# A change to a kernel

A Trainium2 kernel in raw Bass. Each change is traced through the code before it is run; then its result is given, and at the end why.

## The inputs

From the reference program:

~~~python
kernel_name = 'mk_prb_d2_jaxref_r8_1ff470'
~~~

The reference program's inputs, by name, type and shape:

~~~text
L0_attn_x: float32 [32, 256, 128]
L0_attn_Wq: float32 [128, 128]
L0_attn_bq: float32 [128]
L0_attn_Wk: float32 [128, 128]
L0_attn_bk: float32 [128]
L0_attn_Wv: float32 [128, 128]
L0_attn_bv: float32 [128]
L0_attn_Wo: float32 [128, 128]
L0_attn_bo: float32 [128]
L0_attn_g: float32 [16]
L0_attn_Wg1: float32 [64, 128]
L0_attn_bg1: float32 [64]
L0_attn_Wg2: float32 [16, 64]
L0_attn_bg2: float32 [16]
L0_ffn_Wr1: float32 [128, 32]
L0_ffn_br1: float32 [32]
L0_ffn_Wr2: float32 [32, 8]
L0_ffn_br2: float32 [8]
L0_ffn_Ws1: float32 [128, 512]
L0_ffn_bs1: float32 [512]
L0_ffn_Ws2: float32 [512, 128]
L0_ffn_bs2: float32 [128]
L0_ffn_We1: float32 [8, 128, 512]
L0_ffn_be1: float32 [8, 512]
L0_ffn_We2: float32 [8, 512, 128]
L0_ffn_be2: float32 [8, 128]
L1_attn_A_re: float32 [128, 64]
L1_attn_A_im: float32 [128, 64]
L1_attn_log_dt: float32 [128]
L1_attn_C_re: float32 [128, 64]
L1_attn_C_im: float32 [128, 64]
L1_attn_D: float32 [128]
L1_attn_W_out: float32 [128, 256]
L1_attn_b_out: float32 [256]
L1_attn_gamma: float32 [128]
L1_attn_beta: float32 [128]
L1_ffn_attn_nw: float32 [128]
L1_ffn_attn_nb: float32 [128]
L1_ffn_wg: float32 [128, 8]
L1_ffn_inter_w: float32 [8, 128, 512]
L1_ffn_inter_b: float32 [8, 512]
L1_ffn_output_w: float32 [8, 512, 128]
L1_ffn_output_b: float32 [8, 128]
L1_ffn_res_inter_w: float32 [128, 512]
L1_ffn_res_inter_b: float32 [512]
L1_ffn_res_output_w: float32 [512, 128]
L1_ffn_res_output_b: float32 [128]
L1_ffn_res_coef: float32 [128, 2]
~~~

## The kernel

This version passes the check below. Parts that the changes do not touch are left out, as marked.

~~~python
from contextlib import ExitStack, contextmanager
import numpy as np
import concourse.bass as bass
from concourse import mybir
F32 = mybir.dt.float32
F16 = mybir.dt.float16
ALU = mybir.AluOpType
ACT = mybir.ActivationFunctionType
AX = mybir.AxisListType
P = 128
B, T, D = 32, 256, 128
TOKENS = B * T
TILES = TOKENS // P
H, DK = 16, 8
HG = 64
E = 8
EA = E + 1
INTER = 512
KI = INTER // P
# ... lines 20 to 22 left out
GROUP = 4
GROUPS = TILES // GROUP
GN = GROUP * P
# ... lines 26 to 28 left out
LOW = 16
CH = 8
LEAD = 3
KPAD = P + T
WCOLS = E + 2
LOT = 256
# ... lines 35 to 40 stand in the diff
P_OUT = P_BIAS + KI
PACK = P_OUT + D
ROW_ID, ROW_DW, ROW_W2, ROW_E1 = D, D + 1, D + 2, D + 3
ROW = D + 4
# ... lines 45 to 49 left out
C_ID, C_TRI, C_JREV, C_LAG, C_MASK = 0, 128, 256, 264, 296
# ... lines 51 to 56 left out
R_END = R_BO + D
class Chain:
    def __init__(self, engine, sem, first=0):
        self.engine, self.sem, self.first, self.n = engine, sem, first, 0
# ... lines 61 to 65 left out
    def link(self, instruction):
        self.did(instruction)
        self.settle()
@contextmanager
def stage(nc, prefix, names):
    sems = {n: nc.alloc_semaphore(prefix + n) for n in names}
    with nc.Block() as block:
        yield sems, block
    nc.clear_and_free_semaphores(list(sems.values()))
    nc.all_engine_barrier()
def wait_from(engine, sem, value):
    if isinstance(value, int) and value <= 0:
        return
    engine.wait_ge(sem, value)
def staggered(engine, steps, count=GROUPS, buffers=2):
# ... lines 81 to 93 left out
def build(nc, a, out):
    with ExitStack() as ctx:
        def sb(name, shape, dt=F32):
            return ctx.enter_context(nc.sbuf_tensor(name, shape, dt))
        ps = ctx.enter_context(nc.psum_tensor("ps", [P, 8, 512], F32))
        stream = sb("stream", [P, TILES, D])
        xT = sb("xT", [P, TOKENS])
        cst = sb("cst", [P, C_END])
        rows = sb("rows", [P, R_END])
# ... lines 103 to 109 left out
        slots = sb("slots", [P, 2, TILES], mybir.dt.int32)
        table = sb("table", [P, LOTS[0]])
        table_int = sb("table_int", [P, LOTS[0]], mybir.dt.int32)
        slot_dram = [nc.dram_tensor(f"slots{i}", [(LOTS[i] * LOT + i * TOKENS), ROW], F32).ap() for i in range(2)]
        y_dram = [nc.dram_tensor(f"y{i}", [3 * TOKENS + LOTS[i] * LOT, D], F32).ap() for i in range(2)]
        kernel_dram = nc.dram_tensor("conv_kernel", [P, KPAD], F32).ap()
        ident = cst[:, C_ID:C_ID + P]
        m = dict(ps=ps, stream=stream, xT=xT, cst=cst, rows=rows, ident=ident, ident16=ident16,
                 weights=weights, power=power, post=post, kernel_dram=kernel_dram, rowbuf=rowbuf,
                 slots=slots, table=table, table_int=table_int, slot_dram=slot_dram, y_dram=y_dram,
                 xn=rowbuf[:, :, 0:D], ratio=ratio, pack0=pack0)
        m["blank"] = sb("blank", [P, BLANK, ROW])
        m["zero"] = sb("zero", [P, P])
        for name in ("cleared", "blanked", "kernel_stored", "toeplitz0", "toeplitz1", "toeplitz2"):
            m[name] = ctx.enter_context(nc.semaphore(name))
        m["packs_loaded"] = ctx.enter_context(nc.semaphore("packs_loaded"))
# ... lines 126 to 132 stand in the diff
        attention(nc, a, m)
        grouped(nc, a, m, 0)
# ... lines 135 to 144 stand in the diff
    C1 = 6.28125
    C2 = float(np.float32(np.round((TWO_PI - C1) * 2 ** 20) / 2 ** 20))
    C3 = float(np.float32(TWO_PI - C1 - C2))
    L2 = 2 * LOW
    QUADS = L2 // 4
# ... lines 150 to 153 left out
    with ExitStack() as ctx:
        def sb(name, shape, dt=F32):
            return ctx.enter_context(nc.sbuf_tensor(name, shape, dt))
# ... lines 157 to 170 left out
        bias = sb("b_router", [HG + R1, 1])
# ... lines 172 to 175 left out
        zero, blank, xn = m["zero"], m["blank"], m["xn"]
        sem, block = ctx.enter_context(stage(nc, "k_",
            ("s4_loaded", "cst_loaded", "rows_loaded", "w_loaded", "dt", "args", "expo", "sine", "pair", "pick",
                "dcol", "turned_pair", "copied", "product", "product_out", "zeroed", "cleaned", "blank", "chain",
                "ones", "power", "moments", "rstd", "xn_ready", "turned", "xT_ready", "hidden_ready", "relu_ready",
                "gelu_done", "logits") + tuple(f"x{i}" for i in range(LOADS))))
        are, aim, cre, cim = (s4[:, NS * i:NS * (i + 1)] for i in range(4))
        log_dt, skip = s4[:, 4 * NS:4 * NS + 1], s4[:, 4 * NS + 1:4 * NS + 2]
        per_load = TILES // LOADS
        tiles = lambda g: slice(g * GROUP, g * GROUP + GROUP)
        columns = lambda g: slice(g * GN, g * GN + GN)
        def store_kernel(sp):
            sp.wait_ge(sem["product_out"], ROUNDS)
            for h in range(8):
                own = slice(LOW * h, LOW * h + LOW)
                sp.dma_start(m["kernel_dram"][h::8, 0:T].rearrange("g (i j) -> i g j", j=LOW),
                                 product[own, :, own]).then_inc(m["kernel_stored"], 16)
        @block.sync
        def _(sp):
            sp.dma_start(s4[:, :], a["s4"]).then_inc(sem["s4_loaded"], 16)
            for i in range(LOADS):
                some = slice(i * per_load, (i + 1) * per_load)
                sp.dma_start(stream[:, some, :], a["x"].rearrange("(t p) d -> p t d", p=P)[:, some, :])\
                  .then_inc(sem[f"x{i}"], 16)
            sp.wait_ge(sem["blank"], 1)
            rows = BLANK * P
            for i, k in BLANK_CHUNKS:
                if (i, k) == (1, 0):
# ... lines 204 to 211 stand in the diff
        def _(pool):
# ... lines 213 to 219 stand in the diff
            pool.memset(zero[:, :], 0.0).then_inc(sem["zeroed"], 1)
            pool.wait_ge(sem["zeroed"], 1)
# ... lines 222 to 233 left out
        def _(act):
# ... lines 235 to 238 left out
            act.dma_start(m["rows"][:, :], a["rows"]).then_inc(sem["rows_loaded"], 16)
# ... lines 240 to 260 left out
                act.wait_ge(sem["turned"], g + 1)
# ... lines 262 to 264 left out
                act.wait_ge(sem["hidden_ready"], g + 1)
# ... lines 266 to 368 left out
            def normalise(g):
                u = g % 2
                dve.wait_ge(sem["rstd"], g + 1)
                for k in range(GROUP):
                    ins = ts(xn[:, g * GROUP + k, :], stream[:, g * GROUP + k, :], mv[:, u, k, 0:1],
                             rstd[:, u, k:k + 1], ALU.subtract, ALU.mult)
                ins.then_inc(sem["xn_ready"], 1)
# ... lines 376 to 420 left out
                ins.then_inc(sem["turned"], 1)
# ... lines 422 to 427 left out
                  .then_inc(sem["hidden_ready"], 1)
# ... lines 429 to 469 left out
    ps, cst = m["ps"], m["cst"]
    logits = ps[:, 4, :].rearrange("p (t e) -> p t e", e=E)
    with ExitStack() as ctx:
        def sb(name, shape, dt=F32):
            return ctx.enter_context(nc.sbuf_tensor(name, shape, dt))
# ... lines 475 to 482 left out
        before = sb("before2", [P, E, TILES])
        lots = sb("lots", [P, 4, E])
        reached = sb("reached", [P, LOTS[0], E])
        sem, block = ctx.enter_context(stage(nc, "t_",
            ("loaded", "args", "expo", "gate", "gated", "mask", "counts", "chain")))
        jrev = cst[:, C_JREV:C_JREV + E].unsqueeze(1).broadcast_to([P, TILES, E])
        @block.sync
        def _(sp):
            sp.dma_start(wg2[:, :], a["wg2"]).then_inc(sem["loaded"], 16)
            sp.dma_start(gb[:, :], a["gate_bias"]).then_inc(sem["loaded"], 16)
        @block.tensor
        def _(pe):
            pe.wait_ge(sem["loaded"], 32)
            pe.matmul(ps[:, 0, 0:B], wg2[:, :], m["hsum"][:, :], start=True, stop=True).then_inc(sem["gate"], 1)
            count(pe, m, sem, chosen, ones, (1, 2))
        @block.scalar
        def _(act):
            act.wait_ge(sem["loaded"], 32)
            act.wait_ge(sem["gate"], 1)
            act.activation(m["gate"][:, :], ps[:, 0, 0:B], ACT.Sigmoid, bias=gb[:, 0:1], scale=1.0 / T)
            act.activation(gs[:, :], gb[:, 1:2], ACT.Sigmoid).then_inc(sem["gated"], 1)
            act.wait_ge(sem["args"], 1)
            act.activation(z[:, :, :], z[:, :, :], ACT.Exp).then_inc(sem["expo"], 1)
            act.wait_ge(sem["args"], 2)
            act.activation(v[2][:, :], v[2][:, :], ACT.Exp, scale=0.5).then_inc(sem["expo"], 1)
# ... lines 508 to 542 left out
                c.link(dve.tensor_copy(m["slots"][:, choice, :], v[4][:, :]))
# ... lines 544 to 549 left out
def attention(nc, a, m):
    ps, stream, xT, ident, ident16 = m["ps"], m["stream"], m["xT"], m["ident"], m["ident16"]
    QUADS = H // 4
    OUT0, IN, PV, OUT1 = 4, 5, 6, 7
    with ExitStack() as ctx:
        def sb(name, shape, dt=F32):
            return ctx.enter_context(nc.sbuf_tensor(name, shape, dt))
# ... lines 557 to 567 left out
        on = sb("on", [P, 2, D])
        onT = sb("onT", [P, T])
        sem, block = ctx.enter_context(stage(nc, "a_",
            ("loaded", "v_zero", "v_ready", "qk_projected", "qk_ready", "v_projected", "v_taken", "squared", "summed",
                "norms", "normal", "highs", "stacked", "q_turned", "k_turned", "q_taken", "k_taken", "scores",
                "probs", "pv", "oT_ready", "out_turned", "rsum", "on_ready", "on_turned", "onT_ready", "mixed", "added",
                "scattered")))
# ... lines 575 to 579 left out
        def _(sp):
            sp.dma_start(wqkv[:, :], a["wqkv"]).then_inc(sem["loaded"], 16)
            sp.dma_start(wo[:, :], a["wo"]).then_inc(sem["loaded"], 16)
            sp.dma_start(m["packs"][:, :, :], a["experts0"][:, 0:E, :]).then_inc(m["packs_loaded"], 16)
            sp.dma_start(m["pack0"][:, :], a["experts0"][:, E, :]).then_inc(m["pack0_loaded"], 16)
# ... lines 585 to 653 left out
                    pe.wait_ge(sem["added"], b)
# ... lines 655 to 703 left out
            pe.wait_ge(sem["loaded"], 32)
# ... lines 705 to 707 left out
        def _(act):
            def exponent(b, p):
# ... lines 710 to 712 left out
                act.activation(probs[:, p % 4, :, :, :].rearrange("p j k t -> p j (k t)"),
                               ps[:, 2 * (p % 2):2 * (p % 2) + 2, :], ACT.Exp,
                               scale=DK ** -0.5).then_inc(sem["probs"], 1)
# ... lines 716 to 728 left out
        @block.gpsimd
        def _(pool):
# ... lines 731 to 737 stand in the diff
                    scatter(b, n)
            pool.wait_ge(sem["scattered"], 16 * 2 * TILES)
        @block.vector
        def _(dve):
            rows = m["rows"]
            def take_out(b, half):
                dve.wait_ge(sem["pv"], b * QUADS + 2 * half + 2)
                if b:
                    dve.wait_ge(sem["out_turned"], b)
                dve.tensor_copy(oT[:, 2 * half:2 * half + 2, :], ps[:, PV, :].rearrange(
                    "p (g t) -> p g t", t=T)).then_inc(sem["oT_ready"], 1)
# ... lines 749 to 767 left out
                                  AX.X, ALU.add).then_inc(sem["summed"], 1)
            def roots(b):
                dve.wait_ge(sem["summed"], b + 1)
# ... lines 771 to 813 left out
            def gate(b):
                dve.wait_ge(sem["on_turned"], b + 1)
                dve.tensor_scalar(onT[:, :], ps[:, OUT0, 0:T], m["gate"][:, b:b + 1], None, ALU.mult)\
                   .then_inc(sem["onT_ready"], 1)
            def add(b):
                dve.wait_ge(sem["mixed"], b + 1)
                s = stream[:, 2 * b:2 * b + 2, :]
                dve.tensor_tensor(s, s, ps[:, OUT1, 0:T].rearrange("p (t d) -> p t d", d=D), ALU.add)\
                   .then_inc(sem["added"], 1)
# ... lines 823 to 857 left out
    pe.matmul(m["ps"][:, banks[1], :], ones[:, :], flat, start=True, stop=True).then_inc(sem["counts"], 1)
# ... lines 859 to 861 left out
        ins = dve.tensor_tensor_scan(before[:, e, :], ones[:, 0:TILES], totals[:, e, :], 0.0, ALU.mult, ALU.add)
# ... lines 863 to 868 left out
    where = m["slots"][:, choice, tile:tile + 1]
    return pool.indirect_dma_start(m["slot_dram"][layer], bass.IndirectOffsetOnAxis(ap=where, axis=0),
                                   m["rowbuf"][:, tile, :], None)
def grouped(nc, a, m, layer):
    ps, ident = m["ps"], m["ident"]
    lots = LOTS[layer]
    act_func = (ACT.Silu, ACT.Gelu_apprx_tanh)[layer]
    HALVES = LOT // P
    with ExitStack() as ctx:
        def sb(name, shape, dt=F32):
            return ctx.enter_context(nc.sbuf_tensor(f"{name}_{layer}", shape, dt))
        packs = m["packs"]
        own = sb("own", [P, UNROLL, PACK])
        nwb = sb("nwb_g", [P, 2])
        rows = sb("slot_rows", [P, UNROLL, HALVES, ROW])
        xs = sb("slot_x", [P, 2, LOT])
        hidden = sb("slot_h", [P, 2, KI, LOT])
        first = sb("first", [P, UNROLL, HALVES])
        weight = sb("weight", [P, UNROLL, HALVES])
        where = sb("where", [P, UNROLL, HALVES], mybir.dt.int32)
        y = sb("slot_y", [P, UNROLL, HALVES, D])
        sem, block = ctx.enter_context(stage(nc, f"r{layer}_",
            ["loaded", "own_ready", "turned", "x_ready", "upped", "hidden_ready", "downed",
                "first_ready", "picked", "weight_ready", "biased", "y_ready", "y_seen", "y_free"]
               + [f"rows{j}" for j in range(UNROLL)] + [f"sent{j}" for j in range(UNROLL)]))
        slots = m["slot_dram"][layer][0:lots * LOT, :].rearrange("(t p j) d -> p t (j d)", p=P, j=HALVES)
        @block.sync
        def _(sp):
            sp.dma_start(nwb[:, :], a["nwb"]).then_inc(sem["loaded"], 16)
            with sp.Fori(0, lots // UNROLL) as i:
                for j in range(UNROLL):
                    sp.wait_ge(sem["downed"], i * UNROLL + j + 1)
                    sp.wait_ge(sem["weight_ready"], i * UNROLL + j + 1)
                    sp.dma_start(rows[:, j, :, :].rearrange("p h d -> p (h d)"),
                                 slots[:, bass.ds(i * UNROLL + j, 1), :].rearrange("p t d -> p (t d)"))\
                      .then_inc(sem[f"rows{j}"], 16)
# ... lines 905 to 909 left out
                dve.wait_ge(sem["downed"], t + 1)
# ... lines 911 to 926 left out
                dve.wait_ge(sem["turned"], t + 1)
                dve.wait_ge(sem["upped"], (t + 1) * 2)
# ... lines 929 to 933 left out
                ins.then_inc(sem["x_ready"], 1)
            def put_y(t, j):
                dve.wait_ge(sem["weight_ready"], t + UNROLL + 1)
                dve.wait_ge(sem["downed"], t + UNROLL + 1)
                dve.tensor_tensor(y[:, j, :, :], ps[:, 6 + j % 2, 0:HALVES * D].rearrange("p (h d) -> p h d", d=D),
                                  own[:, j, P_OUT:PACK].unsqueeze(1).broadcast_to([P, HALVES, D]),
                                  ALU.add).then_inc(sem["biased"], 1)
                dve.wait_ge(sem["biased"], t + 1)
                for h in range(HALVES):
                    ins = dve.tensor_scalar(y[:, j, h, :], y[:, j, h, :], weight[:, j, h:h + 1], None, ALU.mult)
                ins.then_inc(sem["y_ready"], 1)
            dve.sem_inc(sem["x_ready"], 2)
            dve.sem_inc(sem["y_ready"], 2)
            dve.sem_inc(sem["weight_ready"], UNROLL)
            dve.wait_ge(sem["loaded"], 16)
# ... lines 949 to 954 left out
                pool.wait_ge(sem["y_ready"], t + 3)
# ... lines 956 to 967 left out
            pe.sem_inc(sem["downed"], UNROLL)
            pe.sem_inc(sem["upped"], 4)
            def turn(t, j):
                pe.wait_ge(sem[f"rows{j}"], rows_loaded(t, j))
                pe.wait_ge(sem["x_ready"], t + 1)
                for h in range(HALVES):
                    ins = pe.transpose(ps[:, 4 + j % 2, P * h:P * h + P], rows[:, j, h, 0:D], ident)
                ins.then_inc(sem["turned"], 1)
            def make_hidden(t, j):
                pe.wait_ge(sem["x_ready"], t + 3)
                pe.wait_ge(sem["own_ready"], t + 1)
                pe.wait_ge(sem["hidden_ready"], t + 1)
# ... lines 980 to 983 left out
                        ins.then_inc(sem["upped"], 1)
            def make_out(t, j):
                pe.wait_ge(sem["hidden_ready"], t + 3)
                pe.wait_ge(sem["y_ready"], t + 1)
                for h in range(HALVES):
                    for k in range(KI):
                        n = INTER + D * k
                        ins = pe.matmul(ps[:, 6 + j % 2, P * h:P * h + P], hidden[:, j % 2, k, P * h:P * h + P],
                                        own[:, j, n:n + D], start=(k == 0), stop=(k == KI - 1))
                ins.then_inc(sem["downed"], 1)
# ... lines 994 to 1007 left out
def shared0_and_gate1(nc, a, m):
    ps, stream, xT, ident, z = m["ps"], m["stream"], m["xT"], m["ident"], m["xn"]
    pack = m["pack0"]
    BUFFERS = 2
    EARLY = 12
    with ExitStack() as ctx:
        def sb(name, shape, dt=F32):
            return ctx.enter_context(nc.sbuf_tensor(name, shape, dt))
# ... lines 1016 to 1032 left out
        def _(sp):
            sp.dma_start(wg[:, :], a["wg"]).then_inc(sem["loaded"], 16)
            sp.dma_start(nwb[:, :], a["nwb"]).then_inc(sem["loaded"], 16)
            for g in range(GROUPS):
                if g >= BUFFERS:
                    sp.wait_ge(sem["consumed"], g - BUFFERS + 1)
                for c in range(2):
                    sp.dma_start(routed[:, g % BUFFERS, c, :, :], y[c][:, tiles(g), :])\
                      .then_inc(sem[f"routed{g % BUFFERS}"], 16)
            for q in range(LEAD):
                load_toeplitz(sp, m, q)
# ... lines 1044 to 1068 left out
            def make_out(g):
                pe.wait_ge(sem["hidden_ready"], (g + 1) * KI)
                if g:
                    pe.wait_ge(sem["summed"], g)
                for t in range(GROUP):
                    for k in range(KI):
                        n = P_DOWN + D * k
                        ins = pe.matmul(ps[:, 4, P * t:P * t + P], hidden[:, g % 2, k, P * t:P * t + P],
                                        pack[:, n:n + D], start=(k == 0), stop=(k == KI - 1))
                ins.then_inc(sem["downed"], 1)
# ... lines 1079 to 1140 left out
        def _(dve):
            c = Chain(dve, sem["chain"])
            tt, ts = dve.tensor_tensor, dve.tensor_scalar
            def add_routed(g):
                r = routed[:, g % BUFFERS]
                dve.wait_ge(sem[f"routed{g % BUFFERS}"], 32 * (g // BUFFERS + 1))
                c.link(tt(r[:, 0], r[:, 0], r[:, 1], ALU.add))
                tt(stream[:, tiles(g), :], stream[:, tiles(g), :], r[:, 0], ALU.add).then_inc(sem["consumed"], 1)
# ... lines 1149 to 1164 left out
            def add_and_measure(g):
# ... lines 1166 to 1179 left out
                raised, own = spread[:, u, 0, :], spread[:, u, 1, :]
# ... lines 1181 to 1183 left out
                ts(own, own, EPS_NW, None, ALU.add).then_inc(sem["raised"], 1)
# ... lines 1185 to 1188 left out
            add_routed(0)
            for g in range(GROUPS):
                add_and_measure(g)
                if g + 1 < GROUPS:
                    add_routed(g + 1)
# ... lines 1194 to 1227 stand in the diff
    for k in range(GROUP):
        ins = dve.bn_stats(stats[:, k, :], tile_of(source, first + k))
# ... lines 1230 to 1249 left out
    pool.wait_ge(sem["raised"], g + 1)
    pool.tensor_tensor(rstd, rstd, power[:, 0:GROUP], ALU.pow).then_inc(sem["rstd"], 1)
# ... lines 1252 to 1258 stand in the diff
    CHUNKS, QUADS = D // CH, CH // 4
    SHARED_OUT = 3
# ... lines 1261 to 1266 stand in the diff
        hidden = sb("h1", [P, 2, KI, GN])
        result = sb("result1", [P, GROUP, D])
# ... lines 1269 to 1277 stand in the diff
        n = 3 * GROUP * 2 * D
        z = late[:, n:n + 3 * GN].rearrange("p (u k d) -> p u k d", u=3, d=D)
        yT = late[:, n + 3 * GN:n + 5 * GN].rearrange("p (u n) -> p u n", u=2)
        early = lambda i, e: m["y"][:, 512 * i:512 * i + 64 * e].rearrange("p (t e) -> p t e", e=e)
        gates, mask, place, slot = (early(i, E) for i in range(4))
        before = m["y"][:, 2048:2560].rearrange("p (e t) -> p e t", e=E)
        coef = early(5, 2)
# ... lines 1285 to 1292 stand in the diff
                "normal", "scaled", "added", "scattered")))
        tiles = lambda g: slice(g * GROUP, g * GROUP + GROUP)
        @block.sync
# ... lines 1296 to 1306 stand in the diff
                if q >= 2:
                    pool.wait_ge(sem["convolved"], q - 1)
                for t in range(2):
                    ins = pool.tensor_tensor(
                        xc[:, q % 2, :, t, :], z0[:, t::2, q * CH:q * CH + CH].rearrange("p b c -> p c b"),
                        m["ratio"][:, t::2].unsqueeze(1).broadcast_to([P, CH, B]), ALU.mult)
                ins.then_inc(sem["xc_ready"], 1)
            def scatter(first, n):
                pool.wait_ge(sem["slots"], 1)
                for t in range(first, first + n):
                    scatter_tile(pool, m, 1, t, 0).then_inc(sem["scattered"], 16)
# ... lines 1318 to 1322 left out
            def add(g):
                pool.wait_ge(sem["scaled"], g + 1)
                pool.wait_ge(sem["evicted"], g + 1)
                some = stream[:, tiles(g), :]
                pool.tensor_tensor(some, some, z[:, g % 3, :, :], ALU.add).then_inc(sem["added"], 1)
# ... lines 1328 to 1333 left out
            done = 24
            for g in range(GROUPS + 3):
# ... lines 1336 to 1339 left out
                if done < TILES:
                    scatter(done, 3)
                    done += 3
                    if done + 3 > TILES:
# ... lines 1344 to 1349 stand in the diff
                pe.wait_ge(m[f"toeplitz{q % LEAD}"], 16 * (q // LEAD + 1))
                pe.wait_ge(sem["xc_ready"], q + 1)
                if q >= 2:
                    pe.wait_ge(sem["yb_ready"], q - 1)
# ... lines 1354 to 1363 left out
                ins.then_inc(sem["convolved"], 1)
            def turn(q):
                pe.wait_ge(sem["yb_ready"], q + 1)
                if q < 2:
                    pe.wait_ge(sem["slots"], 1)
                else:
                    pe.wait_ge(sem["placed"], q - 1)
                for t in range(2):
                    for k in range(QUADS):
                        first = (t * QUADS + k) * P
                        ins = pe.transpose(ps[:, TURNED[q % 2], first:first + P], yb[:, q % 2, k, P * t:P * t + P],
# ... lines 1375 to 1389 stand in the diff
                for t in range(GROUP):
# ... lines 1391 to 1405 stand in the diff
                if g == 0:
                    pe.wait_ge(sem["placed"], CHUNKS)
# ... lines 1408 to 1412 left out
            def project(g):
                pe.wait_ge(sem["yT_ready"], g + 1)
                if g:
                    pe.wait_ge(sem["biased"], g)
# ... lines 1417 to 1434 left out
            done = 11
            for g in range(GROUPS):
                turn_y(g)
                half(done)
                done += 1
                project(g)
# ... lines 1441 to 1447 stand in the diff
            def take_chunk(q):
                act.wait_ge(sem["convolved"], q + 1)
                if q >= 2:
                    act.wait_ge(sem["turned"], q - 1)
# ... lines 1452 to 1468 stand in the diff
                if g >= 2:
                    act.wait_ge(sem["projected"], g - 1)
                else:
                    act.wait_ge(sem["convolved"], CHUNKS)
                act.activation(yT[:, g % 2, :], ps[:, GLU_TURN[g % 2], :], ACT.Gelu_apprx_tanh)\
                   .then_inc(sem["yT_ready"], 1)
            def gate(g):
                act.wait_ge(sem["biased"], g + 1)
                act.activation(glu[:, g % 3, :, D:2 * D], glu[:, g % 3, :, D:2 * D], ACT.Tanh, scale=0.5)\
                   .then_inc(sem["tanh"], 1)
            def normalise(g):
                u = g % 3
                act.wait_ge(sem["offset"], g + 1)
                if g >= 3:
                    act.wait_ge(sem["added"], g - 2)
                for k in range(GROUP):
                    ins = act.activation(z[:, u, k, :], glu[:, u, k, 0:D], ACT.Identity,
                                         bias=offset[:, u, k:k + 1], scale=rstd[:, u, k:k + 1])
                ins.then_inc(sem["normal"], 1)
            act.wait_ge(sem["args"], 1)
# ... lines 1489 to 1495 stand in the diff
            take_chunk(1)
            for q in range(2, CHUNKS):
                take_chunk(q)
                if q % 2:
# ... lines 1500 to 1523 stand in the diff
            tt, ts, stt = dve.tensor_tensor, dve.tensor_scalar, dve.scalar_tensor_tensor
            wide = lambda t: t.unsqueeze(2).broadcast_to([P, TILES, E])
            def choose():
                jrev = cst[:, C_JREV:C_JREV + E].unsqueeze(1).broadcast_to([P, TILES, E])
# ... lines 1528 to 1555 left out
            def put_chunk(q):
                dve.wait_ge(sem["turned"], q + 1)
# ... lines 1558 to 1561 left out
                ins.then_inc(sem["placed"], 1)
            def evict(g):
                dve.wait_ge(sem["downed"], g + 1)
                if g:
                    dve.wait_ge(sem["evicted"], g)
                tt(result[:, :, :], ps[:, SHARED_OUT, :].rearrange("p (k d) -> p k d", d=D),
                   pack[:, P_OUT:PACK].unsqueeze(1).broadcast_to([P, GROUP, D]), ALU.add).then_inc(sem["summed"], 1)
                dve.wait_ge(sem["summed"], g + 1)
                for k in range(GROUP):
                    t = g * GROUP + k
                    ins = stt(stream[:, t, :], result[:, k, :], weights[:, t, E:E + 1], stream[:, t, :],
# ... lines 1573 to 1582 stand in the diff
                    dve.wait_ge(sem["normal"], g - 2)
                tt(glu[:, g % 3, :, :], ps[:, GLU[0]:GLU[0] + 2, :].rearrange("p k (j d) -> p (k j) d", d=2 * D),
                   rows[:, R_BOUT:R_BOUT + 2 * D].unsqueeze(1).broadcast_to([P, GROUP, 2 * D]), ALU.add)\
                    .then_inc(sem["biased"], 1)
            def gate_and_measure(g):
# ... lines 1588 to 1590 left out
                stt(value, glu[:, u, :, D:2 * D], 1.0, value, ALU.add, ALU.mult).then_inc(sem["gated"], 1)
# ... lines 1592 to 1599 left out
                ts(rstd[:, u, :], mv[:, u, :, 1], 4 * EPS, None, ALU.add).then_inc(sem["raised"], 1)
            def make_offset(g):
                u = g % 3
                dve.wait_ge(sem["rstd"], g + 1)
                c.link(tt(offset[:, u, :], mv[:, u, :, 0], rstd[:, u, :], ALU.mult))
                tt(offset[:, u, :], zeros[:, :], offset[:, u, :], ALU.subtract).then_inc(sem["offset"], 1)
            def scale(g):
                dve.wait_ge(sem["normal"], g + 1)
                tt(z[:, g % 3, :, :], z[:, g % 3, :, :],
                   rows[:, R_GAMMA:R_GAMMA + D].unsqueeze(1).broadcast_to([P, GROUP, D]), ALU.mult)\
# ... lines 1610 to 1616 stand in the diff
                if q % 2:
                    half(3 + q // 2 - 1)
            put_chunk(CHUNKS - 2)
# ... lines 1620 to 1645 stand in the diff
    c[:, C_TRI:C_TRI + P] = np.triu(np.ones((P, P)), 1)
    c[:, C_JREV:C_JREV + E] = E - np.arange(E)
    down = np.arange(LOW)[::-1]
    c[:, C_LAG:C_LAG + 2 * LOW] = np.concatenate([down, LOW * down])
    c[:, C_COUNT:C_COUNT + LOTS[0]] = np.arange(LOTS[0])
# ... lines 1651 to 1654 left out
def arrange(i):
# ... lines 1656 to 1659 left out
    def pack(up, shared_up, down, shared_down, bias, shared_bias, out, shared_out):
# ... lines 1661 to 1688 left out
    return {k: np.ascontiguousarray(v) for k, v in r.items()}
def kernel(**inputs):
    import concourse.bacc as bacc
    from concourse.bass_utils import run_bass_kernel_spmd
# ... lines 1693 to 1699 stand in the diff
~~~

## The check

Each version is built for the chip and then run in the instruction-level simulator with its race detector on. The run must end, and the outputs must be finite and agree with the reference within bounds. A version can fail by a data race, a semaphore race, a deadlock, NaN or inf, wrong values, a read of memory that it has not written, or a refusal by the build. The simulator fills memory that was never written with NaN and refuses most reads of bytes that still belong to an earlier tile.

## Change 1, to the kernel above

~~~diff
--- before.py
+++ after.py
@@ -35,6 +35,7 @@
 LOTS = (2 * TOKENS // LOT + E, TOKENS // LOT)
 UNROLL = 4
 BLANK = 8
+SPARE = 3
 BLANK_CHUNKS = [(i, k) for i in range(2) for k in range(LOTS[i] * LOT // (BLANK * P))]
 P_DOWN = INTER
 P_BIAS = P_DOWN + KI * D
@@ -126,7 +127,7 @@
         m["pack0_loaded"] = ctx.enter_context(nc.semaphore("pack0_loaded"))
         m["hsum"] = sb("hsum", [HG, B])
         m["gate"] = sb("gate", [P, B])
-        head(nc, a, m)
+        head(nc, a, m, out)
         m["packs"] = sb("packs", [P, E, PACK])
         m["y"] = m["packs"][:, :, :].rearrange("p e n -> p (e n)")[:, 0:TILES * D]
         top2(nc, a, m)
@@ -135,10 +136,8 @@
         with ExitStack() as layer:
             m["toeplitz"] = layer.enter_context(nc.sbuf_tensor("toeplitz", [P, LEAD, CH, T], F32))
             shared0_and_gate1(nc, a, m)
-            middle(nc, a, m)
-        grouped(nc, a, m, 1)
-        add_routed(nc, m, out.rearrange("(t p) d -> p t d", p=P))
-def head(nc, a, m):
+            middle(nc, a, m, out)
+def head(nc, a, m, out):
     ps, cst, stream, xT, ident = m["ps"], m["cst"], m["stream"], m["xT"], m["ident"]
     MAGIC = 1.5 * 2.0 ** 23
     TWO_PI = 2 * np.pi
@@ -204,8 +203,9 @@
                     store_kernel(sp)
                 sp.dma_start(m["slot_dram"][i][rows * k:rows * (k + 1), :].rearrange("(p j) d -> p j d", p=P),
                              blank[:, :, :]).then_inc(m["blanked"], 16)
-            for k in range(TOKENS // rows):
-                sp.dma_start(m["y_dram"][1][rows * k:rows * (k + 1), :].rearrange("(p j) d -> p j d", p=P),
+            for k in range(SPARE):
+                first = TOKENS + k * rows
+                sp.dma_start(out[first:first + rows, :].rearrange("(p j) d -> p j d", p=P),
                              blank[:, :, 0:D]).then_inc(m["cleared"], 16)
             sp.wait_ge(m["kernel_stored"], 16 * (1 + 8))
         @block.gpsimd
@@ -213,7 +213,7 @@
             pool.memset(m["power"][:, :], -0.5).then_inc(sem["power"], 1)
             pool.memset(blank[:, :, :], 0.0).then_inc(sem["cleaned"], 1)
             pool.wait_ge(sem["cleaned"], 1)
-            pool.memset(blank[:, :, ROW_E1:ROW], -1.0)
+            pool.memset(blank[:, :, ROW_W2:ROW], -1.0)
             pool.iota(blank[:, :, ROW_ID], pattern=[[1, BLANK]], base=2 * TOKENS, channel_multiplier=BLANK,
                       allow_small_or_imprecise_dtypes=True).then_inc(sem["blank"], 1)
             pool.memset(pick[:, :, :, :], 0.0).then_inc(sem["pick"], 1)
@@ -731,7 +731,7 @@
             def scatter(b, n):
                 pool.wait_ge(sem["probs"], b * PAIRS + 2 * n + 1)
                 scatter_tile(pool, m, 0, 2 * b + n // 2, n % 2).then_inc(sem["scattered"], 16)
-            pool.wait_ge(m["cleared"], 16 * (TOKENS // (BLANK * P)))
+            pool.wait_ge(m["cleared"], 16 * SPARE)
             pool.wait_ge(m["blanked"], 16 * len(BLANK_CHUNKS))
             for b in range(B):
                 for n in range(4):
@@ -1194,34 +1194,6 @@
                 normalise(g)
             take_logits(7, 0, EARLY)
             take_logits(5, EARLY, GROUPS)
-def add_routed(nc, m, out):
-    stream = m["stream"]
-    buffers = 4
-    with ExitStack() as ctx:
-        routed = ctx.enter_context(nc.sbuf_tensor("routed1", [P, buffers, GROUP, D], F32))
-        sem, block = ctx.enter_context(stage(nc, "z_", ["added", "stored"] + [f"routed{u}" for u in range(buffers)]))
-        y = m["y_dram"][1][0:TOKENS, :].rearrange("(t p) d -> p t d", p=P)
-        @block.sync
-        def _(sp):
-            def load(g, u):
-                wait_from(sp, sem["added"], g - buffers + 1)
-                sp.dma_start(routed[:, u, :, :], y[:, bass.ds(g * GROUP, GROUP), :]).then_inc(sem[f"routed{u}"], 16)
-            staggered(sp, [(load, 0)], GROUPS, buffers)
-        @block.vector
-        def _(dve):
-            def add(g, u):
-                dve.wait_ge(sem[f"routed{u}"], g * (16 // buffers) + (16 - 16 // buffers * u))
-                tiles = stream[:, bass.ds(g * GROUP, GROUP), :]
-                dve.tensor_tensor(tiles, tiles, routed[:, u, :, :], ALU.add).then_inc(sem["added"], 1)
-            staggered(dve, [(add, 0)], GROUPS, buffers)
-        @block.scalar
-        def _(act):
-            def store(g, u):
-                act.wait_ge(sem["added"], g + 1)
-                tiles = bass.ds(g * GROUP, GROUP)
-                act.dma_start(out[:, tiles, :], stream[:, tiles, :]).then_inc(sem["stored"], 16)
-            staggered(act, [(store, 0)], GROUPS, buffers)
-            act.wait_ge(sem["stored"], 16 * GROUPS)
 def tile_of(t, k):
     return t[:, bass.ds(k, 1), :].rearrange("p k d -> p (k d)")
 def moments(dve, sem, g, source, first, stats, mv, rstd, post, eps):
@@ -1252,7 +1224,7 @@
 def load_toeplitz(sp, m, q):
     src = bass.AP(m["kernel_dram"].tensor, q * (CH * KPAD), [[1, P], [KPAD, CH], [1, T]])
     sp.dma_start(m["toeplitz"][:, q % LEAD, :, :], src).then_inc(m[f"toeplitz{q % LEAD}"], 16)
-def middle(nc, a, m):
+def middle(nc, a, m, out):
     ps, stream, xT, ident, rows, cst = m["ps"], m["stream"], m["xT"], m["ident"], m["rows"], m["cst"]
     weights, z0, toeplitz, pack = m["weights"], m["xn"], m["toeplitz"], m["pack0"]
     y = m["y"].rearrange("p (t h) -> p t h", h=D)
@@ -1261,6 +1233,10 @@
     CONV, TURNED = (4, 5), (6, 7)
     GLU_TURN, GLU = (4, 7), (5, 6)
     COUNTS = (6, 7)
+    ROW_TURN = (4, 5)
+    ROW_BUFFERS, SENDS = 3, 4
+    ALL = 2 * GROUPS
+    PER = GROUPS // E
     with ExitStack() as ctx:
         def sb(name, shape, dt=F32):
             return ctx.enter_context(nc.sbuf_tensor(name, shape, dt))
@@ -1269,9 +1245,10 @@
         xc = sb("xc", [P, 2, CH, 2, B])
         yb = sb("yb", [P, 2, QUADS, T])
         w_out = sb("w_out", [P, 2 * D])
+        nwb = sb("nwb1", [P, 2])
         stats, mv = sb("stats2", [P, GROUP, 6]), sb("mv2", [P, 3, GROUP, 2])
         rstd, offset = sb("rstd2", [P, 3, GROUP]), sb("offset2", [P, 3, GROUP])
-        zeros = sb("zeros4", [P, GROUP])
+        zeros, place1 = sb("zeros4", [P, GROUP]), sb("place1", [P, GROUP])
         token = cst[:, C_TOKEN:C_TOKEN + TILES]
         late = toeplitz[:, :, :, :].rearrange("p b c t -> p (b c t)")
         glu = late[:, 0:3 * GROUP * 2 * D].rearrange("p (u k d) -> p u k d", u=3, d=2 * D)
@@ -1285,8 +1262,17 @@
         ones = m["y"][:, 3072:3072 + P]
         v = [m["y"][:, 3584 + 64 * i:3584 + 64 * i + 64] for i in range(4)]
         total = m["y"][:, 4096:4096 + E]
+        rows1 = xT[:, 0:ROW_BUFFERS * GROUP * ROW].rearrange("p (u k d) -> p u k d", u=ROW_BUFFERS, d=ROW)
+        n = ROW_BUFFERS * GROUP * ROW
+        xs = xT[:, n:n + 2 * GN].rearrange("p (u n) -> p u n", u=2)
+        n += 2 * GN
+        routed = xT[:, n:n + SENDS * GN].rearrange("p (u k d) -> p u k d", u=SENDS, d=D)
+        where = sb("where1", [P, SENDS, GROUP], mybir.dt.int32)
+        slots = m["slot_dram"][1][0:TOKENS, :].rearrange("(g p k) d -> g p (k d)", p=P, k=GROUP)
+        final = out[0:TOKENS, :].rearrange("(t p) d -> p t d", p=P)
         sem, block = ctx.enter_context(stage(nc, "m_",
-            ("loaded", "xc_ready", "convolved", "yb_ready", "turned", "placed",
+            tuple(f"rows{j}" for j in range(ROW_BUFFERS)) + tuple(f"sent{j}" for j in range(SENDS)) +
+            ("stored", "rows_turned", "x_ready", "y_biased", "y_ready", "loaded", "xc_ready", "convolved", "yb_ready", "turned", "placed",
                 "upped", "hidden_ready", "downed", "summed", "evicted",
                 "args", "expo", "mask", "counts", "chain", "slots", "zeros",
                 "y_turned", "yT_ready", "projected", "biased", "tanh", "gated", "stats", "raised", "rstd", "offset",
@@ -1296,11 +1282,32 @@
         def _(sp):
             sp.dma_start(pack[:, :], a["experts1"][:, E, :]).then_inc(sem["loaded"], 16)
             sp.dma_start(w_out[:, :], a["w_out"]).then_inc(sem["loaded"], 16)
+            sp.dma_start(nwb[:, :], a["nwb"]).then_inc(sem["loaded"], 16)
             for q in range(LEAD, CHUNKS):
                 sp.wait_ge(sem["convolved"], q - LEAD + 1)
                 load_toeplitz(sp, m, q)
+            def store(g):
+                sp.wait_ge(sem["added"], g + 1)
+                sp.dma_start(final[:, tiles(g), :], stream[:, tiles(g), :]).then_inc(sem["stored"], 16)
+            def load_rows(r):
+                if r >= ROW_BUFFERS:
+                    sp.wait_ge(sem["y_ready"], r - ROW_BUFFERS + 1)
+                sp.dma_start(rows1[:, r % ROW_BUFFERS, :, :].rearrange("p k d -> p (k d)"), slots[r, :, :])\
+                  .then_inc(sem[f"rows{r % ROW_BUFFERS}"], 16)
+            for g in range(GROUPS - 6):
+                store(g)
             sp.wait_ge(sem["y_turned"], GROUPS)
-            sp.dma_start(m["packs"][:, :, :], a["experts1"][:, 0:E, :]).then_inc(m["packs_loaded"], 16)
+            for e in range(E):
+                sp.dma_start(m["packs"][:, e, :], a["experts1"][:, e, :]).then_inc(m["packs_loaded"], 16)
+            sp.wait_ge(sem["scattered"], 16 * TILES)
+            sp.wait_ge(sem["upped"], GROUPS // 2 * KI)
+            for r in range(ROW_BUFFERS):
+                load_rows(r)
+            for g in range(GROUPS - 6, GROUPS):
+                store(g)
+            for r in range(ROW_BUFFERS, GROUPS):
+                load_rows(r)
+            sp.wait_ge(sem["stored"], 16 * GROUPS)
         @block.gpsimd
         def _(pool):
             def take_chunk(q):
@@ -1344,6 +1351,15 @@
                         scatter(done, TILES - done)
                         done = TILES
             pool.wait_ge(sem["scattered"], 16 * TILES)
+            pool.wait_ge(sem["stored"], 16 * GROUPS)
+            for r in range(GROUPS):
+                pool.wait_ge(sem["y_ready"], r + 1)
+                for k in range(GROUP):
+                    pool.indirect_dma_start(
+                        out, bass.IndirectOffsetOnAxis(ap=where[:, r % SENDS, k:k + 1], axis=0),
+                        routed[:, r % SENDS, k, :], None, compute_op=ALU.add).then_inc(sem[f"sent{r % SENDS}"], 16)
+            for j in range(SENDS):
+                pool.wait_ge(sem[f"sent{j}"], 16 * GROUP * (GROUPS // SENDS))
         @block.tensor
         def _(pe):
             def convolve(q):
@@ -1375,15 +1391,23 @@
                                            ident)
                 ins.then_inc(sem["turned"], 1)
             def make_hidden(g):
+                r = g - GROUPS
                 if g == 0:
-                    pe.wait_ge(sem["loaded"], 32)
+                    pe.wait_ge(sem["loaded"], 48)
+                if r >= 0:
+                    pe.wait_ge(sem["x_ready"], r + 1)
+                    pe.wait_ge(m["packs_loaded"], 16 + 16 * (r // PER + 1))
+                    own, x = m["packs"][:, r // PER, :], xs[:, r % 2, :]
+                else:
+                    own, x = pack, xT[:, g * GN:g * GN + GN]
                 for k in range(KI):
                     n = g * KI + k
                     if n >= 3:
                         pe.wait_ge(sem["hidden_ready"], n - 2)
-                    pe.matmul(ps[:, n % 3, :], pack[:, P * k:P * k + P], xT[:, g * GN:g * GN + GN],
+                    pe.matmul(ps[:, n % 3, :], own[:, P * k:P * k + P], x,
                               start=True, stop=True).then_inc(sem["upped"], 1)
             def make_out(g):
+                own = m["packs"][:, (g - GROUPS) // PER, :] if g >= GROUPS else pack
                 pe.wait_ge(sem["hidden_ready"], (g + 1) * KI)
                 if g:
                     pe.wait_ge(sem["summed"], g)
@@ -1391,15 +1415,27 @@
                     for k in range(KI):
                         n = P_DOWN + D * k
                         ins = pe.matmul(ps[:, SHARED_OUT, P * t:P * t + P], hidden[:, g % 2, k, P * t:P * t + P],
-                                        pack[:, n:n + D], start=(k == 0), stop=(k == KI - 1))
+                                        own[:, n:n + D], start=(k == 0), stop=(k == KI - 1))
                 ins.then_inc(sem["downed"], 1)
+            def turn_rows(r):
+                pe.wait_ge(sem[f"rows{r % ROW_BUFFERS}"], 16 * (r // ROW_BUFFERS + 1))
+                if r < 2:
+                    pe.wait_ge(sem["biased"], GROUPS)
+                else:
+                    pe.wait_ge(sem["x_ready"], r - 1)
+                for k in range(GROUP):
+                    ins = pe.transpose(ps[:, ROW_TURN[r % 2], P * k:P * k + P],
+                                       rows1[:, r % ROW_BUFFERS, k, 0:D], ident)
+                ins.then_inc(sem["rows_turned"], 1)
             def half(i):
                 if i == 0:
                     make_hidden(0)
-                elif i == 2 * GROUPS - 1:
-                    make_out(GROUPS - 1)
+                elif i == 2 * ALL - 1:
+                    make_out(ALL - 1)
                 elif i % 2:
                     make_hidden((i + 1) // 2)
+                    if GROUPS <= (i + 1) // 2 + 1 < ALL:
+                        turn_rows((i + 1) // 2 + 1 - GROUPS)
                 else:
                     make_out(i // 2 - 1)
             def turn_y(g):
@@ -1441,7 +1477,7 @@
                 if g in (5, 11):
                     half(done)
                     done += 1
-            for i in range(done, 2 * GROUPS):
+            for i in range(done, 2 * ALL):
                 half(i)
         @block.scalar
         def _(act):
@@ -1452,17 +1488,18 @@
                 act.copy(yb[:, q % 2, :, :], ps[:, CONV[q % 2], :].rearrange("p (j t) -> p j t", t=T)[:, :, ::-1])\
                    .then_inc(sem["yb_ready"], 1)
             def activate(g):
+                own = m["packs"][:, (g - GROUPS) // PER, :] if g >= GROUPS else pack
                 if g >= 2:
                     act.wait_ge(sem["downed"], g - 1)
                 for k in range(KI):
                     n = g * KI + k
                     act.wait_ge(sem["upped"], n + 1)
                     act.activation(hidden[:, g % 2, k, :], ps[:, n % 3, :], ACT.Gelu_apprx_tanh,
-                                   bias=pack[:, P_BIAS + k:P_BIAS + k + 1]).then_inc(sem["hidden_ready"], 1)
+                                   bias=own[:, P_BIAS + k:P_BIAS + k + 1]).then_inc(sem["hidden_ready"], 1)
             def half(i):
                 if i == 0:
                     activate(0)
-                elif i % 2 and i < 2 * GROUPS - 1:
+                elif i % 2 and i < 2 * ALL - 1:
                     activate((i + 1) // 2)
             def take_yT(g):
                 act.wait_ge(sem["y_turned"], g + 1)
@@ -1489,7 +1526,7 @@
             act.activation(gates, gates, ACT.Exp).then_inc(sem["expo"], 1)
             act.wait_ge(sem["args"], 2)
             act.activation(coef, coef, ACT.Exp).then_inc(sem["expo"], 1)
-            act.wait_ge(sem["loaded"], 32)
+            act.wait_ge(sem["loaded"], 48)
             take_chunk(0)
             half(0)
             half(1)
@@ -1500,24 +1537,23 @@
                     half(3 + q // 2 - 1)
             half(10)
             done = 11
-            for g in range(GROUPS + 2):
-                if g < GROUPS:
-                    take_yT(g)
-                if 1 <= g <= GROUPS:
+            for g in range(GROUPS):
+                take_yT(g)
+                if g >= 1:
                     gate(g - 1)
-                if g < GROUPS:
-                    half(done)
-                    done += 1
+                half(done)
+                done += 1
                 if g >= 2:
                     normalise(g - 2)
                 if g in (5, 11):
                     half(done)
                     done += 1
-                if g >= GROUPS - 1:
-                    for i in range(2):
-                        if done < 2 * GROUPS:
-                            half(done)
-                            done += 1
+            half(done)
+            gate(GROUPS - 1)
+            normalise(GROUPS - 2)
+            normalise(GROUPS - 1)
+            for i in range(done + 1, 2 * ALL):
+                half(i)
         @block.vector
         def _(dve):
             c = Chain(dve, sem["chain"])
@@ -1573,10 +1609,31 @@
                               ALU.mult, ALU.add)
                 ins.then_inc(sem["evicted"], 1)
             def half(i):
-                if i == 2 * GROUPS - 1:
-                    evict(GROUPS - 1)
-                elif i and i % 2 == 0:
+                if i and i % 2 == 0:
                     evict(i // 2 - 1)
+            def take_rows(r):
+                dve.wait_ge(sem["rows_turned"], r + 1)
+                if r >= 2:
+                    dve.wait_ge(sem["upped"], (GROUPS + r - 1) * KI)
+                if r >= SENDS:
+                    dve.wait_ge(sem[f"sent{r % SENDS}"], 16 * GROUP * (r // SENDS))
+                some = rows1[:, r % ROW_BUFFERS, :, :]
+                area = float(BLANK * P * (r // 2 % SPARE))
+                c.link(stt(place1[:, :], some[:, :, ROW_W2], -area, some[:, :, ROW_ID], ALU.mult, ALU.add))
+                ts(where[:, r % SENDS, :], place1[:, :], -float(TOKENS), None, ALU.add)
+                ts(xs[:, r % 2, :], ps[:, ROW_TURN[r % 2], :], nwb[:, 0:1], nwb[:, 1:2], ALU.mult, ALU.add)\
+                    .then_inc(sem["x_ready"], 1)
+            def put_y(r):
+                dve.wait_ge(sem["downed"], GROUPS + r + 1)
+                some = routed[:, r % SENDS, :, :]
+                tt(some, ps[:, SHARED_OUT, :].rearrange("p (k d) -> p k d", d=D),
+                   m["packs"][:, r // PER, P_OUT:PACK].unsqueeze(1).broadcast_to([P, GROUP, D]), ALU.add)\
+                    .then_inc(sem["summed"], 1)
+                dve.wait_ge(sem["summed"], GROUPS + r + 1)
+                for k in range(GROUP):
+                    ins = ts(routed[:, r % SENDS, k, :], routed[:, r % SENDS, k, :],
+                             rows1[:, r % ROW_BUFFERS, k, ROW_DW:ROW_DW + 1], None, ALU.mult)
+                ins.then_inc(sem["y_ready"], 1)
             def add_bias(g):
                 dve.wait_ge(sem["projected"], g + 1)
                 if g >= 3:
@@ -1610,7 +1667,7 @@
                     .then_inc(sem["scaled"], 1)
             c.did(dve.memset(zeros[:, :], 0.0))
             choose()
-            dve.wait_ge(sem["loaded"], 32)
+            dve.wait_ge(sem["loaded"], 48)
             half(2)
             for q in range(2, CHUNKS):
                 put_chunk(q - 2)
@@ -1620,26 +1677,32 @@
             half(10)
             put_chunk(CHUNKS - 1)
             done = 11
-            for g in range(GROUPS + 3):
+            for g in range(GROUPS):
                 if g >= 3:
                     scale(g - 3)
-                if 1 <= g <= GROUPS:
+                if g >= 1:
                     gate_and_measure(g - 1)
-                if g < GROUPS:
-                    half(done)
-                    done += 1
-                if 1 <= g <= GROUPS:
+                half(done)
+                done += 1
+                if g >= 1:
                     make_offset(g - 1)
-                if g < GROUPS:
-                    add_bias(g)
+                add_bias(g)
                 if g in (5, 11):
                     half(done)
                     done += 1
-                if g >= GROUPS:
-                    for i in range(2):
-                        if done < 2 * GROUPS:
-                            half(done)
-                            done += 1
+            scale(GROUPS - 3)
+            gate_and_measure(GROUPS - 1)
+            make_offset(GROUPS - 1)
+            take_rows(0)
+            evict(GROUPS - 2)
+            scale(GROUPS - 2)
+            scale(GROUPS - 1)
+            take_rows(1)
+            evict(GROUPS - 1)
+            for r in range(GROUPS):
+                if r + 2 < GROUPS:
+                    take_rows(r + 2)
+                put_y(r)
 def constants():
     c = np.zeros((P, C_END), np.float32)
     c[:, C_ID:C_ID + P] = np.eye(P)
@@ -1693,7 +1756,7 @@
     arrays = arrange(inputs)
     nc = bacc.Bacc("TRN2", target_bir_lowering=False, num_devices=1)
     a = {k: nc.dram_tensor("in_" + k, v.shape, F32, kind="ExternalInput").ap() for k, v in arrays.items()}
-    out = nc.dram_tensor("out", (TOKENS, D), F32, kind="ExternalOutput").ap()
+    out = nc.dram_tensor("out", (TOKENS + SPARE * BLANK * P, D), F32, kind="ExternalOutput").ap()
     build(nc, a, out)
     r = run_bass_kernel_spmd(nc, [{"in_" + k: v for k, v in arrays.items()}], core_ids=[0])
-    return np.asarray(r.results[0]["out"]).reshape(B, T, D)
+    return np.asarray(r.results[0]["out"])[0:TOKENS].reshape(B, T, D)
~~~

### Trace

1. Hunks in order.
- `SPARE = 3`; `out` passed to `head` and `middle`; `grouped(nc, a, m, 1)` and `add_routed` dropped.
- Head clears `out[TOKENS + k*1024 ...]` three times instead of `y_dram[1]`, on `cleared`. Blank rows get -1 in `ROW_W2` too. Attention's pool waits `cleared` at 48.
- `middle` gains `nwb`, `place1`, `where`, views `rows1`, `xs`, `routed` in `xT`, banks `ROW_TURN = (4, 5)`, and semaphores `rows*`, `sent*`, `stored`, `rows_turned`, `x_ready`, `y_ready`.
- Sync: stores, eight pack loads on `packs_loaded`, row loads. Pool: accumulating scatters into `out`.
- PE, ACT and DVE: halves extended to `ALL = 32` groups, with `turn_rows`, `take_rows`, `put_y` and reordered tails.
- `out` grows by 3072 rows; the host slices them off.

2. Spare rows. `BLANK * P` = 1024, so the clears cover rows 8192 to 11263, and `out` has 8192 + 3072 = 11264. A blank row has ID 16384 + 8p + j and W2 = -1. `take_rows` gives area + ID - 8192, with area 0, 1024 or 2048, so 8192 to 11263 at most. In bounds. The clear writes `blank[:, :, 0:D]`, zero from the first memset, after `sem["blank"]`; pool waits for all 48 in attention.

3. Do two accumulates hit one spare row at once? One 1024-row blank chunk matches one expert (`PER = 2` groups of 512 slots), so IDs differ inside it. Groups r and r+6 share an area. `put_y(r)` follows `take_rows(r + 2)`, which waited for the sends of group r-2, hence those of r-6 earlier. `pool.wait_ge(sem["y_ready"], r + 1)` orders the later accumulate. Closed. Accumulation is issued from GpSimd, which the Trainium skill's DMA page requires.

4. Real rows: is `out` stored before it is added to? `pool.wait_ge(sem["stored"], 16 * GROUPS)` is the total of all sixteen stores. A token's index is its ID if its W2 is 0; the layer-1 lines that set W2 and DW (1528 to 1555) are left out, so this is not decided here.

5. The `xT` views. `rows1` takes 3·4·132 = 1584 columns, `xs` runs to 2608, `routed` to 4656, of 8192. The shared expert reads columns 512g. The load waits `upped` 32, groups 0 to 7, columns below 4096; `rows1` and `xs` lie below. `routed` reaches into group 9, and is first written after `downed` 17. Closed.

6. Bank reuse. `turn_rows(0)` and `(1)` write banks 4 and 5 after `biased` 16, which follows every GLU read of bank 5 and, through `yT_ready` and `projected`, every ACT read of bank 4. For r = 2 the wait is `x_ready` 1, so `take_rows(0)` has read bank 4. For r = 15 it is `x_ready` 14, group 13. Bank 3 stays guarded by `summed` g; `put_y` increments `summed`. Closed.

7. Halves and deadlock. Every engine leaves the main loop with done = 11 + 16 + 2 = 29. PE i=29: `make_hidden(15)`, `turn_rows(0)`; i=30: `make_out(14)`; i=31: `make_hidden(16)` needing `x_ready` 1, then `turn_rows(1)`. DVE: `take_rows(0)`, `evict(14)`, scales, `take_rows(1)`, `evict(15)`. `take_rows(0)` needs rows 0, which sync issues after `added` 10, `scattered` 1024 and `upped` 32; none needs evict 14. ACT runs half 29, gate 15, normalise 14 and 15 (`added` 13), then starts at 30 through `done + 1`. Order holds.

8. Middle and last trips. i=33 needs `x_ready` 2, given before `evict(15)`; `turn_rows(2)` needs rows 2, loaded in the first batch. Load r=3 waits `y_ready` 1, from `put_y(0)`, which follows `take_rows(2)`; this frees buffer 0 from all its readers. `take_rows(4)` waits `sent0` 64, four scatters of group 0. i=61 is `make_hidden(31)`, i=62 `make_out(30)`, i=63 `make_out(31)`. Final `sent{j}` is 16·4·4 = 256. No cycle.

9. Semaphore `loaded`: three DMAs make 48, and PE, ACT and DVE now wait 48. `rows{j}`: the next load on one j waits for `y_ready` of the previous, so only one is in flight. `sent{j}`: waits are on totals of what has been issued. `stored`: total. Closed.

10. `packs_loaded`. It stands at 16 after the layer-0 load. Sync then issues, without a wait between,
`for e in range(E): sp.dma_start(m["packs"][:, e, :], ...).then_inc(m["packs_loaded"], 16)`.
PE waits `pe.wait_ge(m["packs_loaded"], 16 + 16 * (r // PER + 1))`: r=0 waits 32, r=2 waits 48, r=14 waits 144. Only the last is the total. Is 32 proof that pack 0 has landed? Every pack DMA spans 128 partitions, so up to 16 engines each add 1 as their share ends. Pack 0 may have given 15 and pack 1 one, and the value is 32 with part of pack 0 missing. The Trainium skill's DMA page says exactly this: with two DMAs in flight on one semaphore, later completions can fill the count, and completion is not FIFO per issuing engine.

11. Does anything else order pack 0 before `make_hidden(16)`? PE's other wait, `x_ready` 1, comes through `rows0`, another DMA on the sync queue, and queue order proves no completion. Sync has waits on `scattered` and `upped` after issuing, none on `packs_loaded`. ACT reads `own[:, P_BIAS + k]` and DVE reads `P_OUT:PACK`, both ordered only through PE. So the wait is ambiguous for r = 0 to 13. Elsewhere the code gives each partial wait its own semaphore (`x{i}`, `toeplitz0..2`, `rows{j}`, `sent{j}`); the old single pack load had one DMA of 16.

12. Other accesses to `packs`: the loads follow `y_turned` 16, after the last read of the alias `y` by the transposes. No write-after-read fault.

13. Small operands: `place1` is linked before `where` reads it; `where` is written ahead of `y_ready` on the same engine. Rewrites come after an intervening `summed` wait. `y_biased` is allocated and unused.

14. Weighing: counts, banks and the spare-row arithmetic hold as printed. The one fault found is the intermediate `packs_loaded` waits, which increments of different in-flight DMAs can meet. A detector that follows DMA increments should report this at the wait for 32, before any wrong value appears. What remains open is whether DMAs of one queue are taken as ordered, and the unseen W2 lines. The forecast is a semaphore race.

Verdict before the run: it fails with a semaphore race (chance of passing: 27 in 100).

### Result

The version passed the check. It also gave the right result on a Trainium2 chip.

## Why change 1 passed

A near version failed with a data race:

~~~text
RaceCondition: Single-core race (core 0)
READ(out) without proper synchronization with prior op WRITE(out) that updates m_sent1 to 208, but this READ only waited on m_sent1 >= 192 since its last clear or decrement (183 increments before that are not counted). Both are SDMA packets (numbered per (queue, engine) ring, over the whole run, in the order their producers registered them): prior is packet #388 on SWDGE queue 0 (qPoolDynamic) engine 2; current is packet #396 on SWDGE queue 0 (qPoolDynamic) engine 2: same ring (engine 2), but no packet from #388 up to (not including) #396 carries DMB, and a bit on the later packet itself order [cut]
[cut]
~~~

From that version to this one:

~~~diff
--- before.py
+++ after.py
@@ -214,5 +214,5 @@
             pool.memset(blank[:, :, :], 0.0).then_inc(sem["cleaned"], 1)
             pool.wait_ge(sem["cleaned"], 1)
-            pool.memset(blank[:, :, ROW_E1:ROW], -1.0)
+            pool.memset(blank[:, :, ROW_W2:ROW], -1.0)
             pool.iota(blank[:, :, ROW_ID], pattern=[[1, BLANK]], base=2 * TOKENS, channel_multiplier=BLANK,
                       allow_small_or_imprecise_dtypes=True).then_inc(sem["blank"], 1)
~~~

The easiest place to break is two accumulating scatters meeting on a spare row of `out`. Blank `ROW_ID` values repeat every 1024 slots, and `PER` is 2 groups of 512, so groups r and r + 2 hold the same ones. Up to r = 11, `take_rows(r + 4)` waits for group r's sends before `put_y(r + 2)` runs. For the pairs 12 and 14, and 13 and 15, no such wait exists, and the line that separates them is `pool.memset(blank[:, :, ROW_W2:ROW], -1.0)`: with W2 at -1, `take_rows` adds `area`, which `r // 2 % SPARE` makes 0, 1024 or 2048.

The near version left W2 at 0, so the area vanished. Its message fits: `sent1` grows by 64 a group, so 192 covers groups 1, 5 and 9, and 208 is the first scatter of group 13. The reader is likely group 15's first scatter: it repeats the blank IDs of group 13's first scatter, and on `sent1` only `take_rows(13)`'s wait for 192 stands behind it. Eight scatters separate the two, and the packets are #388 and #396.

Now groups 13 and 15 use areas 0 and 1024. The same area returns six groups later, and the `sent` waits in `take_rows` cover that earlier group before the new `y_ready`.

The rule, from the message and the DMA page, is that an accumulate reads its destination, and ring order does not order it after an earlier write.

The trace in hindsight. Step 11 went wrong: "`x_ready` 1, comes through `rows0`, another DMA on the sync queue, and queue order proves no completion". It looked only at the order of issue. The DMA page also says that a semaphore increment is a strongly ordered write, landing after every earlier write of its SDMA engine. Each pack load and the load of `rows1` span 128 partitions, so each uses all 16 engines, and sync issues `load_rows(0)` after all eight packs. The full 16 on `rows0`, needed before `x_ready` 1, therefore shows every pack landed. Step 10's early count of 32 is possible, but `make_hidden` waits `x_ready` first, so it exposes nothing. The passing version has that partial wait; whether the checker used this argument is not shown.

Step 3 closed the real risk, though its wait on `take_rows(r + 2)` does not exist for r = 14 and 15; `take_rows(12)` and `take_rows(13)` cover groups 8 and 9 there. Step 4's "A token's index is its ID if its W2 is 0" leaves out the `-float(TOKENS)` in `take_rows`: the index is then the ID minus 8192. Step 14's forecast rested on step 11 and fell with it.

To carry over. When several DMAs share one semaphore with partial waits, check whether another wait already met covers a later DMA of the same queue that uses all 16 engines. For accumulating scatters with padding rows, compute the destination rows of every pair of groups that can be in flight together.
